# A change to a kernel

A Trainium2 kernel in raw Bass. Each change is traced through the code before it is run; then its result is given, and at the end why.

## The inputs

The reference program's inputs, by name, type and shape:

~~~text
x: float32 [1250, 512]
src: int32 [41250]
dst: int32 [41250]
L0_gnn_W1_l: float32 [512, 512]
L0_gnn_b1: float32 [512]
L0_gnn_W1_r: float32 [512, 512]
L0_gnn_W2_l: float32 [512, 512]
L0_gnn_b2: float32 [512]
L0_gnn_W2_r: float32 [512, 512]
L0_ffn_router_w1: float32 [128, 512]
L0_ffn_router_b1: float32 [128]
L0_ffn_router_w2: float32 [8, 128]
L0_ffn_router_b2: float32 [8]
L0_ffn_norm_s_w: float32 [512]
L0_ffn_norm_s_b: float32 [512]
L0_ffn_norm_t_w: float32 [512]
L0_ffn_norm_t_b: float32 [512]
L0_ffn_sp_in_w: float32 [4, 1536, 512]
L0_ffn_sp_in_b: float32 [4, 1536]
L0_ffn_sp_out_w: float32 [4, 512, 512]
L0_ffn_sp_out_b: float32 [4, 512]
L0_ffn_tq_w: float32 [4, 512, 512]
L0_ffn_tq_b: float32 [4, 512]
L0_ffn_tk_w: float32 [4, 512, 512]
L0_ffn_tk_b: float32 [4, 512]
L0_ffn_tv_w: float32 [4, 512, 512]
L0_ffn_tv_b: float32 [4, 512]
L0_ffn_tp_w: float32 [4, 512, 512]
L0_ffn_tp_b: float32 [4, 512]
L0_ffn_cross_in_w: float32 [1536, 512]
L0_ffn_cross_in_b: float32 [1536]
L0_ffn_cross_out_w: float32 [512, 512]
L0_ffn_cross_out_b: float32 [512]
L0_ffn_norm_mlp_w: float32 [512]
L0_ffn_norm_mlp_b: float32 [512]
L0_ffn_mlp_w1: float32 [2048, 512]
L0_ffn_mlp_b1: float32 [2048]
L0_ffn_mlp_w2: float32 [512, 2048]
L0_ffn_mlp_b2: float32 [512]
~~~

## The kernel

This version passes the check below. Parts that the changes do not touch are left out, as marked.

~~~python
from collections import namedtuple
from contextlib import ExitStack
import concourse.bass as bass
from concourse import mybir
F32 = mybir.dt.float32
F32R = mybir.dt.float32r
BF16 = mybir.dt.bfloat16
I32 = mybir.dt.int32
ALU = mybir.AluOpType
ACT = mybir.ActivationFunctionType
AX = mybir.AxisListType
ds = bass.ds
T, D, H, HD, NEXP = 1250, 512, 8, 64, 4
P = 125
NT = T // P
KC = D // 128
# ... lines 17 to 19 left out
EG = 4
# ... lines 21 to 27 left out
SCALE = float(HD) ** -0.5
# ... lines 29 to 32 left out
DCH = [(0, 418), (418, 416), (834, 416)]
NPC = len(DCH) * KC
G1N = NT + NPC
X_LOADS = [(0, 2), (2, 5), (5, NT)]
# ... lines 37 to 50 stand in the diff
    return 6 + i % 2
def Sems(make, prefix, names):
    names = names.split()
    return namedtuple(prefix, names)(*[make(f"{prefix}_{n}") for n in names])
class Chain:
    def __init__(self, eng, sem, base=0):
        self.eng, self.sem, self.base, self.n = eng, sem, base, 0
    def __call__(self, ins):
        self.n += 1
        ins.then_inc(self.sem, 1)
        self.eng.wait_ge(self.sem, self.base + self.n)
class Attn:
    def __init__(self, turn, causal):
        self.turn, self.causal = turn, causal
        self.S = NT // 2 if causal else NT
# ... lines 66 to 78 left out
        self.qin0 = 32 * H * turn
# ... lines 80 to 95 left out
        for bank, (j0, count) in enumerate(self.spans):
# ... lines 97 to 152 left out
def gnn_ffn_program(nc, x, src, dst, weights, qkv_bias, out_bias, row_bias, ln_cols, mlp_b1,
                    router_w1, router_w2, router_b1, router_b2, out):
    with ExitStack() as ctx:
        def sb(name, shape, dt=F32):
            return ctx.enter_context(nc.sbuf_tensor(name, shape, dt))
        def sem(name):
            return ctx.enter_context(nc.semaphore(name))
        F = sb("F", [128, 22872])
        R = sb("R", [128, 22740], F32R)
        w_raw = sb("w_raw", [128, 2, 512])
        w_hi = sb("w_hi", [128, 4, 512], F32R)
        w_lo = sb("w_lo", [128, 4, 512], F32R)
        TB = sb("TB", [128, 3, 512])
# ... lines 166 to 169 left out
        bcol = sb("bcol", [128, 12])
        bcol_q = sb("bcol_q", [128, 4])
        ocol = sb("ocol", [128, 4])
        lncol = sb("lncol", [128, 6, 4])
        b1col = sb("b1col", [128, 16])
        stats = sb("stats", [128, 2, 6])
        mv = sb("mv", [128, 2, 2])
        sd = sb("sd", [128, 2, 2])
        mr1 = sb("mr1", [128, NT, 2])
# ... lines 179 to 184 stand in the diff
        flags = sb("flags", [1, 2], I32)
        ps = ctx.enter_context(nc.psum_tensor("ps", [128, 8, BANK], F32))
        def flat(a):
            return ps[:, 3 * a:3 * a + 3, :].rearrange("p a b -> p (a b)")
        def rows(a):
            return a.rearrange("p (i f) -> p i f", i=NT)
        def cols(a):
            return a.rearrange("p (k t) -> p k t", k=KC)
        AT = F[:, 0:NT * TA].rearrange("p (h d) -> p h d", h=NT)
        RW = rows(F[:, 12700:17820])
        ZT = cols(F[:, 17872:22872])
# ... lines 196 to 227 left out
        QK = F[:, 0:10000].rearrange("p (j m t) -> p j m t", j=2, m=KC)
        V = rows(F[:, 10000:15120])
        XR = cols(F[:, 10000:15000])
        PW = F[:, 15120:17872].rearrange("p (b t) -> p b t", b=2)
        PB = PW[:, :, 0:T]
# ... lines 233 to 238 stand in the diff
        RT = cols(F[:, 12700:17700])
        ones_sq = F[0:P, 17700:17828]
        SA = F[0:P, 17872:19122]
        RB = F[:, 19122:20372]
        part_sums = F[0:P, 20372:22462]
        scaled = [F[:, 20372 + 418 * i:20790 + 418 * i] for i in range(2)]
        total = [F[:, 21208 + 418 * i:21626 + 418 * i] for i in range(3)]
        x_again = [F[0:P, 17872 + 512 * i:18384 + 512 * i] for i in range(NT - 1)] + [TB[0:P, 0, :]]
        rsum = TB[0:P, 2, 0:4 * NT].rearrange("p (a n) -> p a n", a=2)
        rinv = TB[0:P, 2, 4 * NT:6 * NT]
# ... lines 249 to 255 stand in the diff
        HB = 12096
        AC = [R[0:P, 20240 + 418 * i:20658 + 418 * i] for i in range(5)]
        QSH = [R[:, HB:HB + 1250], R[:, HB + 1250:HB + 2500]]
        QSL = [R[:, HB + 2500:HB + 3750], R[:, HB + 3750:HB + 5000]]
        KS = [R[:, HB + 5000:HB + 6250], R[:, HB + 6250:HB + 7500]]
        VS = [R[0:P, HB + 7500 + 1280 * b:HB + 8780 + 1280 * b].rearrange("p (c n) -> p c n", c=NT) for b in range(2)]
# ... lines 262 to 264 left out
        mask_r = R[0:P, HB + 10500:HB + 10500 + P + 2]
        mask = TB[0:P, 2, 128:128 + P + 2]
# ... lines 267 to 280 left out
                    [:, lo - first:hi - first, i % 2, 0:P])
        deg_d = nc.dram_tensor("deg_d", [NT, P], F32, kind="Internal").ap()
        mm_d = nc.dram_tensor("mm_d", [2, EC], F32, kind="Internal").ap()
# ... lines 284 to 289 stand in the diff
            return eng.snap((widest * 205) >> 12)
        const_ok, small_in, w_split, w_used = (sem(n) for n in ("const_ok", "small_in", "w_split", "w_used"))
        w_in = [sem("w_in0"), sem("w_in1")]
        ln_names = "var std nrm tr ev lk"
# ... lines 294 to 321 stand in the diff
            hi, lo = (v.rearrange("p i (b d) -> p i b d", b=2) for v in views)
            value = rinv.rearrange("p (b i) -> p i b", b=2)[:, i0:i1, :].unsqueeze(3).to_broadcast([P, i1 - i0, 2, HD])
            return hi, lo, value
        block = ctx.enter_context(nc.Block())
        @block.sync
        def _(eng):
            def load_units(unit, count, dram):
                for j in range(count):
                    if not isinstance(unit, int) or unit + j >= 2:
                        eng.wait_ge(w_split, 2 * (unit + j) - 2)
                    eng.dma_start(w_raw[:, j % 2, :], weights[ds(dram + j, 1), :, :].rearrange("a p c -> p (a c)")
                                  ).then_inc(w_in[j % 2], 16)
            def load_row(n, row):
                if n:
                    eng.wait_ge(row_free, n)
                eng.dma_start(brow[0:P, :], row_bias[ds(row, 1), :].to_broadcast([P, D])).then_inc(row_in, 16)
# ... lines 338 to 364 left out
            eng.wait_ge(deg.inv, 3)
# ... lines 366 to 370 left out
            eng.wait_ge(sp["h"].lo, NPC)
            for i in range(NT):
                eng.dma_start(x_again[i], x[i, :, :]).then_inc(xa_in, 16)
            eng.wait_ge(w_split, 30)
            eng.dma_start(w1r, router_w1).then_inc(r.in_, 16)
            eng.dma_start(w2r, router_w2).then_inc(r.in_, 16)
            with eng.Fori(0, NT) as i:
                eng.wait_ge(ysum, i + 1)
                eng.dma_start(x1_d[ds(i, 1), :, :].rearrange("a p f -> p (a f)"),
                              RW[0:P, ds(i, 1), :].rearrange("p a f -> p (a f)")).then_inc(x1_st, 16)
            eng.wait_ge(x1_st, 16 * NT)
            eng.wait_ge(r.i, 2)
# ... lines 383 to 407 stand in the diff
            load_units(UNIT["qt"], 4, e_t * 16 + T0)
            for m in range(4):
# ... lines 410 to 416 stand in the diff
            load_units(UNIT["ut"], 4, e_t * 16 + (T0 + 12))
            eng.wait_ge(A.cut, 26 * H)
# ... lines 419 to 425 stand in the diff
            load_units(UNIT["kc"], 8, C0 + 4)
            eng.wait_ge(pj["qk"].a, 24)
            eng.wait_ge(qc_in, 16)
            load_heads(KC_)
            load_row(4, ROWB["uc"])
            eng.wait_ge(A.cut, 39 * H)
            eng.dma_start(XL[0:P], x1_d.rearrange("i p f -> p i f")).then_inc(xl_in, 16)
# ... lines 433 to 437 left out
            for i in range(NT):
                eng.wait_ge(fin, i + 1)
                eng.dma_start(out[i, :, :], ACC[0:P, i, :]).then_inc(out_st, 16)
            eng.wait_ge(out_st, 16 * NT)
        @block.gpsimd
        def _(eng):
# ... lines 444 to 449 left out
            eng.affine_select(out=ident[:], in_=ident[:], compare_op=ALU.not_equal, fill=1.0, base=0,
                              pattern=[[-1, 128]], channel_multiplier=1).then_inc(const_ok, 1)
# ... lines 452 to 460 left out
            def hi_part(to, a):
                return eng.tensor_tensor(to, a, zero[0:to.shape[0], :].to_broadcast(list(to.shape)), ALU.add)
            def cut_unit(u, s):
# ... lines 464 to 473 left out
                eng.wait_ge(w_split, 2 * u + 1)
                eng.tensor_tensor(w_lo[:, s, :], w_raw[:, s % 2, :], w_hi[:, s, :].bitcast(F32), ALU.subtract
                                  ).then_inc(w_split, 1)
            def cut_units(unit, end):
                for u in range(unit, end):
                    cut_unit(u, u % 4)
            def spread(K, hp):
                q = K.pairs0 + hp
                eng.wait_ge(A.inv, q + 1)
                if hp:
                    eng.wait_ge(A.bc, 3 * q)
                for part in range(2):
                    hi, lo, value = inverse_part(K, part)
                    eng.tensor_tensor(hi, value, zero[0:P, :].unsqueeze(2).unsqueeze(3).to_broadcast(list(hi.shape)),
                                      ALU.add).then_inc(A.ihi, 1)
                    eng.wait_ge(A.ihi, 2 * q + part + 1)
                    eng.tensor_tensor(lo, value, hi.bitcast(F32), ALU.subtract).then_inc(A.ilo, 1)
            def unit_r():
                eng.wait_ge(x1_st, 16 * NT)
# ... lines 493 to 504 stand in the diff
                eng.wait_ge(xl_in, 16)
                for i in range(NT):
                    y = YL[0:P, i, :]
                    eng.tensor_scalar(y, XL[0:P, i, :], mr1[0:P, i, 0:1], mr1[0:P, i, 1:2], ALU.subtract, ALU.mult
                                      ).then_inc(y_norm, 1)
                    eng.wait_ge(y_norm, i + 1)
                    eng.tensor_tensor(y, y, brow[0:P, :], ALU.add).then_inc(y_ready, 1)
                eng.wait_ge(y_ready, NT)
                eng.sem_inc(row_free, 1)
            def ahead(K):
                return 1 if K.causal else 2
            def cut_heads(K):
                for hp in range(H // 2):
                    for b in range(2):
                        n0 = K.cuts0 + 26 * hp + 13 * b
                        eng.wait_ge((A.qin0, A.qin1)[b], K.qin0 + 64 * hp + 64)
                        eng.sem_inc(held, 1)
                        hi_part(QSH[b], QSL[b].bitcast(F32)).then_inc(A.cut, 1)
                        eng.wait_ge(A.cut, n0 + 1)
                        eng.sem_inc(held, 1)
                        for part, sl in enumerate(K_CUTS):
# ... lines 526 to 528 left out
                            eng.wait_ge(A.cut, n0 + 2 + 2 * part)
                            eng.tensor_tensor(keys, keys.bitcast(F32), top_.bitcast(F32), ALU.subtract
                                              ).then_inc(A.cut, 1)
                            eng.wait_ge(A.cut, n0 + 3 + 2 * part)
                            eng.sem_inc(held, 1)
                        hi_part(KS[b][0:64, :], KS[b][0:64, :].bitcast(F32)).then_inc(A.cut, 1)
                        eng.wait_ge(A.cut, n0 + 10)
                        eng.tensor_tensor(QSL[b], QSL[b].bitcast(F32), QSH[b].bitcast(F32), ALU.subtract
                                          ).then_inc(A.cut, 1)
                        eng.wait_ge(A.cut, n0 + 11)
                        if hp:
                            eng.wait_ge(A.pv, K.group((2 * hp + b - 1) * K.G - 1))
                        eng.sem_inc(held, 1)
                        eng.wait_ge(pj["v"].v, NT * (K.turn + 1))
                        vh = V[0:P, :, 128 * hp + 64 * b:128 * hp + 64 * b + 64]
                        eng.tensor_copy(VS[b][:, :, 0:64], vh).then_inc(A.cut, 1)
                        eng.wait_ge(A.cut, n0 + 12)
                        eng.sem_inc(held, 1)
                        eng.tensor_tensor(VS[b][:, :, 64:128], vh, VS[b][:, :, 0:64].bitcast(F32), ALU.subtract
# ... lines 548 to 556 stand in the diff
                eng.wait_ge(A.bc, 3 * (K.pairs0 + H // 2))
            eng.wait_ge(const_ok, 12)
            cut_units(0, 4)
            eng.wait_ge(ln0.tr, NT + 2)
            eng.memset(F[0:P, 0:5120], 0.0).then_inc(at_zero, 1)
            cut_units(4, 8)
            eng.wait_ge(deg.sum, 3)
            cut_units(8, UNIT["qs"])
            eng.wait_ge(xa_in, 16 * NT)
            for i in range(NT):
                eng.wait_ge(pj["g"].v, G1N + NT + i + 1)
# ... lines 568 to 577 stand in the diff
            cut_units(UNIT["uc"] + ahead(KC_), UNIT["mlp"])
            for i in range(NT):
                tk = slice(P * i, P * i + P)
                eng.wait_ge(ln3.ev, i + 3)
                eng.tensor_tensor(X0[0][:, :, tk], ZT[:, :, tk], zero[:, :].unsqueeze(2).to_broadcast([128, KC, P]),
                                  ALU.add).then_inc(sp["m"].hi, 1)
# ... lines 584 to 587 left out
        def _(eng):
            def three(to, ah, al, bh, bl, first, last):
                eng.matmul(to, ah, bh, start=first, stop=False)
                eng.matmul(to, al, bh, start=False, stop=False)
                return eng.matmul(to, ah, bl, start=False, stop=last)
            def turn(L, b, i, source=None):
                eng.wait_ge(L.nrm, i + 1)
                eng.wait_ge(L.ev, i + 1)
# ... lines 596 to 600 left out
            def product_cols(J, unit, X, free, n0=0, k_ready=None, k0=0, last=None, rows=None, tiles=None):
                for m in range(4):
                    eng.wait_ge(w_split, 2 * (unit + m) + 2)
                    if not isinstance(n0, int) or n0 + m >= 2:
                        eng.wait_ge(free, n0 + m - 1)
                    if rows is not None and m < 2:
                        eng.wait_ge(rows[0], rows[1 + m])
                    if last is not None and m < 2:
                        eng.wait_ge(last[0], last[1] - 1 + m)
                    def part(k, lo, n):
                        wk = slice(128 * k, 128 * k + 128)
                        return three(flat(m % 2)[:, lo:lo + n], w_hi[:, m, wk], w_lo[:, m, wk],
                                     X[0][:, k, lo:lo + n], X[1][:, k, lo:lo + n], k == 0, k == KC - 1)
                    if m == 0 and k_ready is not None:
                        for k in range(KC):
                            eng.wait_ge(k_ready, k0 + k + 1)
                            for lo, n in CHUNKS:
                                ins = part(k, lo, n)
                    else:
                        for lo, n in CHUNKS:
                            if m == 0 and tiles is not None:
                                eng.wait_ge(tiles, -(-(lo + n) // P))
                            for k in range(KC):
                                ins = part(k, lo, n)
                    ins.then_inc(w_used, 1)
# ... lines 626 to 645 left out
            def product_rows(J, unit, X, free, n0=0, ready=None, k0=0, again=False, evicted=None,
                             chunks=None, held_at=()):
                for lo, hi in BLOCKS:
                    for k in range(KC):
                        if k == 0 and chunks is not None:
                            eng.wait_ge(chunks, KC * sum(1 for at, n in DCH if at < P * hi))
                        if lo == 0:
                            eng.wait_ge(w_split, 2 * (unit + k) + 2)
                            if ready is not None:
                                eng.wait_ge(ready, k0 + k + 1)
                        for i in range(lo, hi):
                            tk = slice(P * i, P * i + P)
                            if k == 0 and i >= 8:
                                eng.wait_ge(free, n0 + i - 7)
                            elif k == 0 and again:
                                eng.wait_ge(free, n0 - NT + (i + 9 if i < 2 else i + 1))
                            if k == 0 and i in (2, 5) and evicted is not None:
                                eng.wait_ge(evicted[0], evicted[1] - (1 if i == 2 else 0))
                            for tile, came, count in held_at:
                                if k == 0 and i == tile:
                                    eng.wait_ge(came, count)
                            ins = three(ps[0:P, bank_of(i), :], X[0][:, k, tk], X[1][:, k, tk],
                                        w_hi[:, k, :], w_lo[:, k, :], k == 0, k == KC - 1)
                            if k == KC - 1:
                                ins.then_inc(J.ps, 1)
                        if hi == NT and k < KC - 1:
                            ins.then_inc(w_used, 1)
                eng.wait_ge(J.ps, n0 + NT)
                eng.sem_inc(w_used, 1)
# ... lines 675 to 687 left out
            def gather_cols(nlo):
                A = ag[0]
                for c, (lo, n) in enumerate(DCH):
                    for k in range(NT):
# ... lines 692 to 695 left out
                        for m in range(KC):
                            if k == 0 and c:
                                if c == 2:
                                    eng.wait_ge(A.dv, m + 1)
# ... lines 700 to 711 left out
                        if (c, k) in ((0, 4), (0, 7), (1, 7)):
                            d = ((0, 4), (0, 7), (1, 7)).index((c, k))
                            at, count = DCH[d]
                            eng.wait_ge(deg.sum, d + 1)
                            if d == 2:
# ... lines 717 to 722 stand in the diff
                if g >= 4:
                    eng.wait_ge(at_added, g - 3)
                for c in range(EG):
                    ins = eng.matmul(ps[:, g % 4, 0:WK], oh_lo[:, g % RING, c, :], oh_key[:, g % RING, c, :],
# ... lines 727 to 741 left out
            def aggregate(nlo):
                L, A = ln2, ag[1]
# ... lines 744 to 765 left out
            def scores(K, n):
# ... lines 767 to 803 left out
            def values(K, m, lo, hi):
                h = m // K.G
                if lo == 0:
                    last = 2 * m + 1 if not K.causal else h * K.S + min(2 * (m % 3) + 1, K.S - 1)
# ... lines 808 to 819 left out
                if hi >= len(chunks):
                    ins.then_inc(A.pv, 1)
            def spread_inverses(K, pair, j, bank):
                q = K.pairs0 + pair
                eng.wait_ge(A.ilo, 2 * q + (2 if j == 2 else 1))
                if K.turn == 0 and pair == 0 and j == 0:
                    eng.wait_ge(unit_ok, 2)
# ... lines 827 to 829 left out
                    for m in range(2):
                        ins = eng.matmul(to, views[m][:, i - i0, :], ident_r, start=(m == 0), stop=(m == 1))
                ins.then_inc(A.bc, 1)
# ... lines 833 to 839 stand in the diff
                    if n + 1 < K.N:
                        scores(K, n + 1)
                    if K.causal and h and k == 0:
# ... lines 843 to 854 left out
                    if K.broadcast(n) is not None:
                        pair, j, m = K.broadcast(n)
                        eng.wait_ge(A.post, K.group(m))
# ... lines 858 to 884 left out
            product_rows(pj["g"], UNIT["g2l"], X0, pj["g"].v, n0=G1N, chunks=sp["h"].lo,
                         held_at=[(i, ag[0].dv, NPC - 3 + i - 2) for i in range(2, 6)])
            product_rows(pj["g"], UNIT["g2r"], X0, pj["g"].v, n0=G1N + NT, again=True)
            eng.wait_ge(pj["g"].v, G1N + 2 * NT)
            eng.wait_ge(e.ev, 2)
# ... lines 890 to 893 left out
            ins.then_inc(r.tr, 1)
            eng.wait_ge(r.in_, 32)
            eng.wait_ge(r.col, 1)
            for k in range(KC):
                ins = eng.matmul(ps[:, 5, 8:9], w1r[:, 128 * k:128 * k + 128], rt[:, 1 + k:2 + k],
                                 start=(k == 0), stop=(k == KC - 1))
            ins.then_inc(r.h, 1)
# ... lines 901 to 921 stand in the diff
            for i in range(NT + 2):
                if i < NT:
                    product_tile(pj["uc"], i, UNIT["uc"], X1, pj["uc"].v, ready=sp["oc"].lo)
                if i >= 2:
                    j = i - 2
                    eng.wait_ge(ln3.nrm, j + 1)
                    eng.wait_ge(ln3.ev, j + 1)
# ... lines 929 to 931 left out
                    ins.then_inc(ln3.tr, 1)
# ... lines 933 to 942 left out
        def _(eng):
# ... lines 944 to 956 left out
            def bias_cols(J, unit, dst_, bias, scale, n0=0):
                for m in range(4):
                    eng.wait_ge(w_used, unit + m + 1)
                    eng.activation(dst_[:, m, :], flat(m % 2)[:, 0:T], ACT.Identity, bias=bias[:, m:m + 1],
                                   scale=scale).then_inc(J.a, 1)
            def attend(K):
                def exponentials(n):
# ... lines 964 to 967 left out
                    for part, (i, at, blocks, first) in enumerate(K.parts(n)):
                        u = NT * (h % 2) + i
                        ins = eng.activation(PW[0:P, n % 2, P * first:P * first + P * blocks],
                                             flat(n % 2)[0:P, at:at + P * blocks], ACT.Exp,
                                             bias=ngm[0:P, 2 * (n % 2) + part:2 * (n % 2) + part + 1],
# ... lines 973 to 1020 left out
            def aggregate():
                A, L = ag[1], ln2
# ... lines 1023 to 1041 left out
            def squares(g):
                if g >= 2:
                    eng.wait_ge(lo_ready, g - 1)
                for c in range(EA):
                    ins = eng.activation(sq_lo[:, g % 2, c, :], iota_b[:, 0:128], ACT.Square,
                                         bias=loT[:, EG * g + c:EG * g + c + 1])
                ins.then_inc(lo_sq, 1)
            def one_hots(g):
# ... lines 1050 to 1052 left out
                eng.activation(oh_lo[:, g % RING, 0:EA, :].rearrange("p g c -> p (g c)"),
                               sq_lo[:, g % 2, :, :].rearrange("p g c -> p (g c)"), ACT.Relu,
                               bias=ones[0:P, 0:1], scale=-1.0).then_inc(lo_ready, 1)
# ... lines 1056 to 1068 left out
            def rectified(q):
                (lo, n), m = DCH[q // KC], q % KC
                eng.wait_ge(G.cnt, q + 1)
                eng.activation(X0[0][:, m, lo:lo + n], total[q % 3][:, 0:n], ACT.Relu).then_inc(sp["h"].hi, 1)
            for c, (lo, n) in enumerate(DCH):
                for k in range(NT):
# ... lines 1075 to 1077 left out
                    eng.activation(AC[s % 4][:, 0:n], AT[0:P, k, lo:lo + n], ACT.Copy).then_inc(G.hi, 1)
# ... lines 1079 to 1084 left out
            eng.wait_ge(r.tr, 1)
            eng.activation(rt[:, 1:5], ps[:, 5, 0:4], ACT.Copy, scale=1.0 / T).then_inc(r.col, 1)
            eng.wait_ge(small_in, 80)
            eng.wait_ge(r.h, 1)
# ... lines 1089 to 1096 stand in the diff
                cut_hi(S, lambda k: ZT[:, k, :], X, False)
            def out_hi(J, n0, X=X0):
# ... lines 1099 to 1122 stand in the diff
            for i in range(NT + 2):
                if i < NT:
                    eng.wait_ge(ln3.var, i + 1)
                    eng.activation(sd[0:P, i % 2, 0:1], mv[0:P, i % 2, 1:2], ACT.Sqrt, bias=eps_t[0:P, :]
                                   ).then_inc(ln3.std, 1)
                if i >= 2:
                    j = i - 2
                    eng.wait_ge(ln3.tr, j + 3)
# ... lines 1131 to 1133 left out
                    ins.then_inc(ln3.ev, 1)
            def mlp(q):
                for m in range(4):
                    eng.wait_ge(w_used, 8 * q + (UNIT["mlp"] + m + 1))
# ... lines 1138 to 1145 left out
        def _(eng):
# ... lines 1147 to 1149 left out
            link = Chain(eng, e.lk)
# ... lines 1151 to 1202 left out
            def cut_lo(S, get, X):
                for k in range(KC):
                    eng.wait_ge(S.hi, k + 1)
                    eng.tensor_tensor(X[1][:, k, :], get(k), X[0][:, k, :].bitcast(F32), ALU.subtract).then_inc(S.lo, 1)
# ... lines 1207 to 1228 left out
            def row_bias(J, dst_, n0, i, at=bank_of):
# ... lines 1230 to 1237 left out
            def aggregate(nlo):
                A, L = ag[1], ln2
# ... lines 1240 to 1245 left out
                def residual(i):
# ... lines 1247 to 1377 left out
            sum_link = Chain(eng, deg.lk)
# ... lines 1379 to 1453 left out
            link = Chain(eng, r.lk)
            link(eng.tensor_tensor(rt[0:1, 24:32], ps[0:1, 5, 16:24], rt[0:1, 8:16], ALU.add))
            for j in range(2):
                lg = rt[0:1, 24 + 4 * j:28 + 4 * j]
                link(eng.tensor_reduce(out=rt[0:1, 32:33], in_=lg, op=ALU.max, axis=AX.X))
                link(eng.scalar_tensor_tensor(out=rt[0:1, 36:40], in0=lg, scalar=rt[0:1, 32:33], in1=rt[0:1, 16:20],
# ... lines 1460 to 1467 stand in the diff
                    eng.wait_ge(A.scores, K.super(n))
                    for part, (_, at, blocks, _) in enumerate(K.parts(n)):
                        ins = eng.tensor_reduce(out=ngm[0:P, 2 * (n % 2) + part:2 * (n % 2) + part + 1],
                                                in_=flat(n % 2)[0:P, at:at + P * blocks], op=ALU.max, axis=AX.X,
                                                negate=True)
                    ins.then_inc(A.negmax, 1)
                def probs_lo(n):
                    for bank, part, lo, hi in K.runs[n % K.S]:
                        j0 = K.spans[bank][0]
                        eng.wait_ge(A.hi, K.run(n, bank))
                        eng.tensor_tensor(probs_run(K, n, 1, part, lo, hi),
                                          ps[0:P, 3 * (n % 2) + bank, P * (lo - j0):P * (hi - j0)]
                                          .rearrange("p (c t) -> p c t", c=hi - lo),
                                          probs_run(K, n, 0, part, lo, hi).bitcast(F32), ALU.subtract).then_inc(A.lo, 1)
                def output(m):
                    h = m // K.G
                    b = h % 2
                    eng.wait_ge(A.bot, K.group(m))
# ... lines 1486 to 1531 left out
            def out_val(J, unit, n0, residual=False, X=X0):
                for m in range(4):
                    eng.wait_ge(w_used, unit + m + 1)
                    if residual:
                        ins = eng.scalar_tensor_tensor(out=PB[:, m % 2, :], in0=flat(m % 2)[:, 0:T],
                                                       scalar=ocol[:, m:m + 1], in1=XR[:, m, :], op0=ALU.add, op1=ALU.add)
                    else:
                        ins = eng.tensor_scalar(PB[:, m % 2, :], flat(m % 2)[:, 0:T], ocol[:, m:m + 1], None, ALU.add)
                    ins.then_inc(J.v, 1)
                    eng.wait_ge(J.a, n0 + m + 1)
                    eng.tensor_tensor(X[1][:, m, :], PB[:, m % 2, :], X[0][:, m, :].bitcast(F32), ALU.subtract
                                      ).then_inc(J.t, 1)
            eng.wait_ge(small_in, 80)
# ... lines 1545 to 1568 stand in the diff
            J = pj["uc"]
            c = Chain(eng, ln3.lk)
            def attended(i):
                y = YL[0:P, i, :]
                eng.wait_ge(y_ready, i + 1)
                eng.wait_ge(J.ps, i + 1)
                eng.tensor_tensor(y, ps[0:P, 6 + i % 2, :], y, ALU.add).then_inc(J.v, 1)
                eng.wait_ge(J.v, i + 1)
                stat(ln3, i % 2, y, c)
            def normed(i):
# ... lines 1579 to 1581 left out
                eng.wait_ge(ln3.tr, i + 1)
                eng.tensor_scalar(TB[0:P, b, :], YL[0:P, i, :], mv[0:P, b, 0:1], sd[0:P, b, 1:2],
                                  ALU.subtract, ALU.mult).then_inc(ln3.nrm, 1)
# ... lines 1585 to 1603 left out
                eng.tensor_tensor(ACC[0:P, i, :], ACC[0:P, i, :], brow[0:P, :], ALU.add).then_inc(pj["m2"].a, 1)
# ... lines 1605 to 1632 left out
            for i in range(NT):
                eng.wait_ge(J2.ps, NT * q + i + 1)
                eng.tensor_tensor(ACC[0:P, i, :], ps[0:P, bank_of(i), :], ACC[0:P, i, :], ALU.add).then_inc(fin, 1)
                eng.wait_ge(fin, i + 1)
                eng.sem_inc(J2.v, 1)
def kernel(**inputs):
# ... lines 1639 to 1643 left out
    def by_rows(w):
        return w.T.reshape(-1, 128, w.shape[0]).reshape(-1, 128, 512)
    def by_blocks(w):
        return w.reshape(-1, 128, KC, 128).transpose(0, 3, 2, 1).reshape(-1, 128, 512)
    def by_cols(b):
        return b.reshape(-1, 128).T
    units = [(by_blocks if n == "L0_gnn_W1_r" else by_rows)(a[n])
# ... lines 1651 to 1668 stand in the diff
        "dst": a["dst"],
        "weights": np.concatenate(units),
        "qkv_bias": np.stack(qkv),
        "out_bias": np.stack(outs),
        "row_bias": np.stack(row_bias),
# ... lines 1674 to 1692 left out
~~~

## The check

Each version is built for the chip and then run in the instruction-level simulator with its race detector on. The run must end, and the outputs must be finite and agree with the reference within bounds. A version can fail by a data race, a semaphore race, a deadlock, NaN or inf, wrong values, a read of memory that it has not written, or a refusal by the build. The simulator fills memory that was never written with NaN and refuses most reads of bytes that still belong to an earlier tile.

## Change 1, to the kernel above

~~~diff
--- before.py
+++ after.py
@@ -37,14 +37,15 @@
 HG = NT // 2
 NQ = 4
 BLOCKS = [(0, 3), (3, 6), (6, NT)]
-ORDER = ["g1l", "g1r", "g2l", "g2r", "qs", "ks", "vs", "us", "qc", "qt", "kt", "vt", "ut", "kc", "vc", "uc"]
+ORDER = ["g1l", "g1r", "g2l", "g2r", "qs", "ks", "vs", "qo", "qt", "kt", "vt", "ut", "kc", "vc", "uc"]
 UNIT = {n: 4 * i for i, n in enumerate(ORDER)}
 UNIT["mlp"] = 4 * len(ORDER)
 G0, S0 = 0, 16
 T0 = S0 + 16 * NEXP
 C0 = T0 + 16 * NEXP
 M0 = C0 + 16
-ROWB = dict(g1=0, g2=1, vs=2, vt=2 + NEXP, vc=2 + 2 * NEXP, uc=3 + 2 * NEXP, m2=4 + 2 * NEXP)
+N0 = M0 + 32
+ROWB = dict(g1=0, g2=1, vs=2, vt=2 + NEXP, vc=2 + 2 * NEXP, uc=3 + 2 * NEXP, m2=4 + 2 * NEXP, us=5 + 2 * NEXP)
 def bank_of(i):
     return (6 + i) % 8
 def pair_bank(i):
@@ -179,6 +180,7 @@
         rcnt = sb("rcnt", [128, NT, 1])
         rt = sb("rt", [128, 48])
         b1g = rt[:, 40:44]
+        bq_add = rt[:, 44:48]
         eps_t = sb("eps_t", [128, 1])
         zero = sb("zero", [128, 1])
         idx_i = sb("idx_i", [1, 2], I32)
@@ -233,6 +235,12 @@
         ACC = rows(F[:, 0:5120])
         XL = rows(F[:, 4880:10000])
         YL = V
+        w_cut = [[R[:, 10000 + 4096 * p + 2048 * n:12048 + 4096 * p + 2048 * n].rearrange("p (j c) -> p j c", j=KC)
+                  for n in range(2)] for p in range(2)]
+        w_two = [F[:, 5000 + 2048 * n:7048 + 2048 * n].rearrange("p (j c) -> p j c", j=KC) for n in range(2)]
+        w_nat = F[:, 10000:12048].rearrange("p (j c) -> p j c", j=KC)
+        us_row, us_by = F[:, 12048:12560], F[:, 12560:13072]
+        w_comp = F[:, 15120:17168].rearrange("p (k e) -> p k e", k=KC)
         w1r = w_raw[:, 0, :]
         w2r = F[:, 17820:17828]
         y_sum = brow[0:P, :]
@@ -249,7 +257,7 @@
         ngm = TB[0:P, 2, 64:68]
         comb = [TB[0:HD, b, 0:504] for b in range(2)]
         X0 = (cols(R[:, 0:5000]), cols(R[:, 5000:10000]))
-        X1 = (cols(R[:, 10000:15000]), cols(R[:, 15000:20000]))
+        X1 = (cols(R[:, 12096:17096]), cols(R[:, 17096:22096]))
         Y = (rows(R[:, 10000:15120]), rows(R[:, 15120:20240]))
         AS = [[R[0:P, 20240 + 1250 * p + 625 * h:20240 + 1250 * p + 625 * h + 625]
                .rearrange("p (c d) -> p c d", c=5) for h in range(2)] for p in range(2)]
@@ -284,6 +292,7 @@
         x1_d = nc.dram_tensor("x1_d", [NT, P, D], F32, kind="Internal").ap()
         zt_d = nc.dram_tensor("zt_d", [128, KC, T], F32, kind="Internal").ap()
         xt_d = nc.dram_tensor("xt_d", [128, KC, T], F32, kind="Internal").ap()
+        wq_d = nc.dram_tensor("wq_d", [KC, 128, D], F32, kind="Internal").ap()
         qc_d = nc.dram_tensor("qc_d", [128, KC, T], F32, kind="Internal").ap()
         def passes(eng):
             widest = eng.value_load(flags[0:1, 1:2], min_val=0, max_val=T - 1)
@@ -294,28 +303,29 @@
         ln0, ln2, ln3 = (Sems(sem, n, ln_names) for n in ("lnx", "lnz", "lnm"))
         y_norm, y_ready = sem("y_norm"), sem("y_ready")
         x_in = [sem(f"x_in{i}") for i in range(3)]
+        comp = Sems(sem, "comp", "in_ row hi lo ps ev st")
         deg = Sems(sem, "deg", "lk sum ps free inv mem")
         sp = {n: Sems(sem, "cut_" + n, names) for n, names in
               dict(x="hi lo", h="hi lo", s="val hi lo", os="hi lo", t="val hi lo st0 st1", ot="hi lo", oc="hi lo",
                    m="hi lo").items()}
         pj = {n: Sems(sem, "prod_" + n, names) for n, names in
               dict(g="ps a v", qk="a", v="ps v", u="a v t", uc="ps v", m1="a v t", m2="ps a v").items()}
-        A = Sems(sem, "att", "qin0 qin1 cut scores negmax exp tr hi lo pv inv ihi ilo bc bot post norm lk")
+        A = Sems(sem, "att", "qin0 qin1 cut scores negmax exp tr hi lo pv inv ihi ilo bc bot post norm")
         KS_, KT_, KC_ = Attn(0, False), Attn(1, True), Attn(2, False)
         KT_.after(KS_)
         KC_.after(KT_)
-        ag = [Sems(sem, f"agg{n}", "hi lo pe cnt dv") for n in range(2)]
+        ag = [Sems(sem, f"agg{n}", names) for n, names in enumerate(("hi lo pe cnt dv", "hi lo pe dv"))]
         e = Sems(sem, "edge", "in_ lk tr mm mmd mmi base flags ev")
         key_ready, lo_sq, lo_ready, oh_used, at_zero, at_added = (
             sem(n) for n in ("key_ready", "lo_sq", "lo_ready", "oh_used", "at_zero", "at_added"))
         far = Sems(sem, "far", "lk ready used added")
         at_done = sem("at_done")
         r = Sems(sem, "router", "in_ sums tr col h he l i lk")
-        bcol_in = [sem(f"bcol_in{i}") for i in range(4)]
-        ocol_in = [sem(f"ocol_in{i}") for i in range(2)]
-        row_in, row_free, xr_in, qc_st, qc_in, zt_in, x1_st, fin, out_st, biasq, mask_ok, ysum, xa_in, x_sum, xl_in, zt_st, held = (
+        bcol_in = sem("bcol_in")
+        ocol_in = sem("ocol_in")
+        row_in, row_free, xr_in, qc_st, qc_in, zt_in, x1_st, fin, out_st, biasq, ysum, xa_in, x_sum, xl_in, zt_st, held = (
             sem(n) for n in ("row_in", "row_free", "xr_in", "qc_st", "qc_in", "zt_in", "x1_st", "fin", "out_st",
-                             "biasq", "mask_ok", "ysum", "xa_in", "x_sum", "xl_in", "zt_st", "held"))
+                             "biasq", "ysum", "xa_in", "x_sum", "xl_in", "zt_st", "held"))
         unit_ok, acc_ok = sem("unit_ok"), sem("acc_ok")
         def inverse_part(K, part):
             i0, i1, views = spread_views(K)[part]
@@ -383,25 +393,34 @@
             e_s = eng.value_load(idx_i[0:1, 0:1], min_val=0, max_val=NEXP - 1)
             load_units(UNIT["qs"], 2, e_s * 16 + S0)
             e_t = eng.value_load(idx_i[0:1, 1:2], min_val=0, max_val=NEXP - 1)
-            eng.dma_start(bcol[:], qkv_bias[ds(e_s, 1), :, :].rearrange("a p c -> p (a c)")).then_inc(bcol_in[0], 16)
-            eng.dma_start(ocol[:], out_bias[ds(e_s, 1), :, :].rearrange("a p c -> p (a c)")).then_inc(ocol_in[0], 16)
+            eng.dma_start(bcol[:], qkv_bias[ds(e_s, 1), :, :].rearrange("a p c -> p (a c)")).then_inc(bcol_in, 16)
             load_row(1, e_s + ROWB["vs"])
+            eng.dma_start(w_two[0], weights[ds(e_s * 16 + (S0 + 12), KC), :, :].rearrange("j p c -> p j c")
+                          ).then_inc(comp.in_, 16)
+            eng.dma_start(w_two[1], weights[C0:C0 + KC, :, :].rearrange("j p c -> p j c")).then_inc(comp.in_, 16)
             load_units(UNIT["qs"] + 2, 2, e_s * 16 + (S0 + 2))
+            eng.dma_start(us_row, row_bias[ds(e_s + ROWB["us"], 1), :].to_broadcast([128, D])).then_inc(comp.row, 16)
+            eng.dma_start(w_nat, weights[N0:N0 + KC, :, :].rearrange("j p c -> p j c")).then_inc(comp.row, 16)
             eng.dma_start(zt_d, ZT).then_inc(zt_st, 16)
-            load_units(UNIT["ks"], 8, e_s * 16 + (S0 + 4))
+            load_units(UNIT["ks"], 6, e_s * 16 + (S0 + 4))
+            eng.wait_ge(comp.ev, KC)
+            eng.dma_start(wq_d.rearrange("k p e -> p k e"), w_comp).then_inc(comp.st, 16)
+            load_units(UNIT["ks"] + 6, 2, e_s * 16 + (S0 + 10))
             eng.wait_ge(pj["qk"].a, 8)
             eng.wait_ge(zt_st, 16)
             load_heads(KS_)
-            load_units(UNIT["us"], 4, e_s * 16 + (S0 + 12))
-            load_units(UNIT["qc"], 4, C0)
-            eng.dma_start(bcol[:], qkv_bias[2 * NEXP, :, :]).then_inc(bcol_in[1], 16)
+            eng.wait_ge(comp.st, 16)
+            for m in range(4):
+                u = UNIT["qo"] + m
+                eng.wait_ge(w_split, 2 * u - 2)
+                eng.dma_start(w_raw[:, u % 2, :].rearrange("p (k o) -> p k o", k=KC),
+                              wq_d[:, :, 128 * m:128 * m + 128].rearrange("k p o -> p k o")).then_inc(w_in[u % 2], 16)
+            eng.dma_start(bcol[:], qkv_bias[2 * NEXP, :, :]).then_inc(bcol_in, 16)
             load_row(2, e_t + ROWB["vt"])
             eng.wait_ge(sp["os"].lo, KC)
             eng.wait_ge(zt_st, 16)
             eng.dma_start(ZT, zt_d).then_inc(zt_in, 16)
-            eng.wait_ge(pj["u"].v, 4)
-            eng.dma_start(ocol[:], out_bias[ds(e_t + NEXP, 1), :, :].rearrange("a p c -> p (a c)")
-                          ).then_inc(ocol_in[1], 16)
+            eng.dma_start(ocol[:], out_bias[ds(e_t, 1), :, :].rearrange("a p c -> p (a c)")).then_inc(ocol_in, 16)
             for k in range(KC):
                 eng.wait_ge(sp["t"].val, k + 1)
                 eng.dma_start(xt_d[:, k, :], PB[:, k % 2, :]).then_inc((sp["t"].st0, sp["t"].st1)[k % 2], 16)
@@ -410,7 +429,7 @@
                 eng.wait_ge(pj["qk"].a, 9 + m)
                 eng.dma_start(qc_d[:, m, :], QK[:, 0, m, :]).then_inc(qc_st, 16)
             eng.dma_start(bcol[:], qkv_bias[ds(e_t + NEXP, 1), :, :].rearrange("a p c -> p (a c)")
-                          ).then_inc(bcol_in[2], 16)
+                          ).then_inc(bcol_in, 16)
             load_units(UNIT["kt"], 8, e_t * 16 + (T0 + 4))
             eng.wait_ge(pj["qk"].a, 20)
             load_heads(KT_)
@@ -419,7 +438,7 @@
             eng.wait_ge(sp["t"].st0, 32)
             eng.wait_ge(sp["t"].st1, 32)
             eng.dma_start(XR, xt_d).then_inc(xr_in, 16)
-            eng.dma_start(bcol[:], qkv_bias[2 * NEXP, :, :]).then_inc(bcol_in[3], 16)
+            eng.dma_start(bcol[:], qkv_bias[2 * NEXP, :, :]).then_inc(bcol_in, 16)
             load_row(3, ROWB["vc"])
             eng.wait_ge(qc_st, 16 * 4)
             eng.dma_start(QK[:, 0, :, :], qc_d).then_inc(qc_in, 16)
@@ -493,12 +512,12 @@
                 hi_part(ident_r[:, 0:P], ident[0:P, 0:P]).then_inc(unit_ok, 1)
                 eng.tensor_tensor(ident_r[:, P:P + 1], zero[0:P, :], zero[0:P, :], ALU.add).then_inc(unit_ok, 1)
                 eng.wait_ge(ln2.tr, NT + 2)
-                eng.memset(mask, 0.0).then_inc(mask_ok, 1)
-                eng.wait_ge(mask_ok, 1)
+                eng.memset(mask, 0.0).then_inc(unit_ok, 1)
+                eng.wait_ge(unit_ok, 3)
                 eng.affine_select(out=mask[:, 1:P + 1], in_=mask[:, 1:P + 1], compare_op=ALU.is_ge, fill=-1e30, base=0,
-                                  pattern=[[-1, P]], channel_multiplier=1).then_inc(mask_ok, 1)
-                eng.wait_ge(mask_ok, 2)
-                hi_part(mask_r, mask).then_inc(mask_ok, 1)
+                                  pattern=[[-1, P]], channel_multiplier=1).then_inc(unit_ok, 1)
+                eng.wait_ge(unit_ok, 4)
+                hi_part(mask_r, mask).then_inc(unit_ok, 1)
             def residual_rows():
                 eng.wait_ge(A.cut, 39 * H)
                 eng.wait_ge(row_in, 16 * 5)
@@ -548,9 +567,9 @@
                                           ).then_inc(A.cut, 1)
                     if hp:
                         if hp == 1:
-                            eng.wait_ge(w_used, UNIT[("us", "ut", "uc")[K.turn]])
+                            eng.wait_ge(w_used, UNIT[("qo", "ut", "uc")[K.turn]])
                         spread(K, hp - 1)
-                u = UNIT[("us", "ut", "uc")[K.turn]]
+                u = UNIT[("qo", "ut", "uc")[K.turn]]
                 cut_units(u, u + ahead(K))
                 if K.turn == 2:
                     residual_rows()
@@ -568,10 +587,10 @@
                 eng.sem_inc(held, 1)
                 rw = RW[0:P, i, :]
                 eng.tensor_tensor(rw, rw, x_again[i], ALU.add).then_inc(x_sum, 1)
-            cut_units(UNIT["qs"], UNIT["us"])
+            cut_units(UNIT["qs"], UNIT["qo"])
             unit_r()
             cut_heads(KS_)
-            cut_units(UNIT["us"] + ahead(KS_), UNIT["ut"])
+            cut_units(UNIT["qo"] + ahead(KS_), UNIT["ut"])
             cut_heads(KT_)
             cut_units(UNIT["ut"] + ahead(KT_), UNIT["uc"])
             cut_heads(KC_)
@@ -717,6 +736,15 @@
                                 eng.wait_ge(A.dv, 1)
                             eng.matmul(ps[:, (7, 6, 0)[d], 0:count], ones_sq, SA[:, at:at + count],
                                        start=True, stop=True).then_inc(deg.ps, 1)
+            def composite(k):
+                eng.wait_ge(comp.lo, 2)
+                if k >= 2:
+                    eng.wait_ge(comp.ev, k - 1)
+                dk = slice(128 * k, 128 * k + 128)
+                for j in range(KC):
+                    ins = three(ps[:, pair_bank(k), :], w_cut[0][0][:, j, dk], w_cut[1][0][:, j, dk],
+                                w_cut[0][1][:, j, :], w_cut[1][1][:, j, :], j == 0, j == KC - 1)
+                ins.then_inc(comp.ps, 1)
             def group(g):
                 eng.wait_ge(lo_ready, g + 1)
                 eng.wait_ge(key_ready, g + 1)
@@ -833,7 +861,7 @@
             def attend(K):
                 if K.causal:
                     eng.wait_ge(unit_ok, 1)
-                    eng.wait_ge(mask_ok, 3)
+                    eng.wait_ge(unit_ok, 5)
                 scores(K, 0)
                 for n in range(K.N + 2):
                     h, k = divmod(n, K.S)
@@ -901,21 +929,21 @@
             eng.wait_ge(r.he, 1)
             eng.matmul(ps[0:1, 5, 16:24], rt[:, 5:6], w2r, start=True, stop=True).then_inc(r.l, 1)
             product_cols(pj["qk"], UNIT["qs"], X0, pj["qk"].a, n0=0, k_ready=sp["s"].lo)
+            for k in range(KC):
+                composite(k)
             product_cols(pj["qk"], UNIT["ks"], X0, pj["qk"].a, n0=4)
-            product_rows(pj["v"], UNIT["vs"], X0, pj["v"].v, n0=0 * NT, evicted=(pj["qk"].a, 8))
+            product_rows(pj["v"], UNIT["vs"], X0, pj["v"].v, n0=0 * NT, evicted=(pj["qk"].a, 8), held_at=[(0, comp.ev, KC)])
             eng.wait_ge(pj["v"].v, 0 * NT + 8)
             attend(KS_)
-            product_cols(pj["u"], UNIT["us"], X0, pj["u"].v, k_ready=sp["os"].lo)
-            product_cols(pj["qk"], UNIT["qc"], X1, pj["qk"].a, n0=8, k_ready=pj["u"].t,
-                         last=(pj["u"].v, 4))
+            product_cols(pj["qk"], UNIT["qo"], X1, pj["qk"].a, n0=8, k_ready=sp["os"].lo)
             product_cols(pj["qk"], UNIT["qt"], X0, pj["qk"].a, n0=12, k_ready=sp["t"].lo)
             product_cols(pj["qk"], UNIT["kt"], X0, pj["qk"].a, n0=16)
             product_rows(pj["v"], UNIT["vt"], X0, pj["v"].v, n0=1 * NT, evicted=(pj["qk"].a, 20))
             eng.wait_ge(pj["v"].v, 1 * NT + 8)
             attend(KT_)
-            product_cols(pj["u"], UNIT["ut"], X1, pj["u"].v, n0=4, k_ready=sp["ot"].lo)
-            product_cols(pj["qk"], UNIT["kc"], X0, pj["qk"].a, n0=20, k_ready=pj["u"].t, k0=4,
-                         last=(pj["u"].v, 8))
+            product_cols(pj["u"], UNIT["ut"], X1, pj["u"].v, k_ready=sp["ot"].lo)
+            product_cols(pj["qk"], UNIT["kc"], X0, pj["qk"].a, n0=20, k_ready=pj["u"].t,
+                         last=(pj["u"].v, 4))
             product_rows(pj["v"], UNIT["vc"], X0, pj["v"].v, n0=2 * NT, evicted=(pj["qk"].a, 24))
             eng.wait_ge(pj["v"].v, 2 * NT + 8)
             attend(KC_)
@@ -1089,8 +1117,16 @@
             eng.activation(rt[:, 5:6], ps[:, 5, 8:9], ACT.Gelu, bias=rt[:, 0:1]).then_inc(r.he, 1)
             cut_hi(sp["s"], lambda k: PB[:, k % 2, :], X0, True)
             eng.wait_ge(biasq, 1)
-            bias_cols(pj["qk"], UNIT["qs"], QK[:, 0], bcol_q, SCALE)
+            for m in range(4):
+                eng.wait_ge(w_used, UNIT["qs"] + m + 1)
+                eng.activation(QK[:, 0, m, :], flat(m % 2)[:, 0:T], ACT.Identity, bias=bcol_q[:, m:m + 1],
+                               scale=SCALE).then_inc(pj["qk"].a, 1)
+                if m in (1, 2):
+                    eng.wait_ge(comp.in_, 32)
+                    eng.activation(w_cut[0][m - 1], w_two[m - 1], ACT.Copy).then_inc(comp.hi, 1)
+            eng.wait_ge(comp.lo, 2)
             bias_cols(pj["qk"], UNIT["ks"], QK[:, 1], bcol[:, 4:8], 1.0)
+            eng.wait_ge(comp.st, 16)
             attend(KS_)
             def cut_out(S, K, X=X1):
                 eng.wait_ge(A.norm, 3 * (K.pairs0 + H // 2))
@@ -1099,24 +1135,27 @@
                 for m in range(4):
                     eng.wait_ge(J.v, n0 + m + 1)
                     eng.activation(X[0][:, m, :], PB[:, m % 2, :], ACT.Copy).then_inc(J.a, 1)
-            cut_out(sp["os"], KS_, X0)
-            out_hi(pj["u"], 0, X1)
+            cut_out(sp["os"], KS_)
+            def temporal_hi(k):
+                eng.wait_ge(sp["t"].val, k + 1)
+                eng.activation(X0[0][:, k, :], PB[:, k % 2, :], ACT.Copy).then_inc(sp["t"].hi, 1)
+            eng.wait_ge(biasq, 2)
             for m in range(4):
-                eng.wait_ge(sp["t"].val, m + 1)
-                eng.activation(X0[0][:, m, :], PB[:, m % 2, :], ACT.Copy).then_inc(sp["t"].hi, 1)
-                if m == 0:
-                    eng.wait_ge(biasq, 2)
-                eng.wait_ge(w_used, UNIT["qc"] + m + 1)
+                if m >= 2:
+                    temporal_hi(m)
+                eng.wait_ge(w_used, UNIT["qo"] + m + 1)
                 eng.activation(QK[:, 0, m, :], flat(m % 2)[:, 0:T], ACT.Identity, bias=bcol_q[:, m:m + 1],
                                scale=SCALE).then_inc(pj["qk"].a, 1)
+                if m < 2:
+                    temporal_hi(m)
             eng.wait_ge(biasq, 3)
             eng.wait_ge(qc_st, 16 * 4)
             bias_cols(pj["qk"], UNIT["qt"], QK[:, 0], bcol_q, SCALE)
             bias_cols(pj["qk"], UNIT["kt"], QK[:, 1], bcol[:, 4:8], 1.0)
             attend(KT_)
             cut_out(sp["ot"], KT_)
-            out_hi(pj["u"], 4)
-            eng.wait_ge(bcol_in[3], 16)
+            out_hi(pj["u"], 0)
+            eng.wait_ge(bcol_in, 64)
             bias_cols(pj["qk"], UNIT["kc"], QK[:, 1], bcol[:, 4:8], 1.0)
             attend(KC_)
             cut_out(sp["oc"], KC_)
@@ -1460,8 +1499,8 @@
                                               op0=ALU.is_equal, op1=ALU.mult))
                 link(eng.tensor_reduce(out=rt[0:1, 33:34], in_=rt[0:1, 36:40], op=ALU.max, axis=AX.X))
                 eng.tensor_scalar(idx_i[0:1, j:j + 1], rt[0:1, 33:34], -1.0, 4.0, ALU.mult, ALU.add).then_inc(r.i, 1)
-            def scaled_bias(n, came):
-                eng.wait_ge(came, 16)
+            def scaled_bias(came):
+                eng.wait_ge(bcol_in, came)
                 eng.tensor_scalar(bcol_q[:], bcol[:, 0:4], SCALE, None, ALU.mult).then_inc(biasq, 1)
             def attend(K):
                 def greatest(n):
@@ -1545,24 +1584,32 @@
             eng.wait_ge(r.h, 1)
             eng.wait_ge(x1_st, 16 * NT)
             cut_affine(sp["s"], 0, 1, X0)
-            scaled_bias(1, bcol_in[0])
+            scaled_bias(16)
+            for n in range(2):
+                eng.wait_ge(comp.hi, n + 1)
+                eng.tensor_tensor(w_cut[1][n], w_two[n], w_cut[0][n].bitcast(F32), ALU.subtract).then_inc(comp.lo, 1)
+            for k in range(KC):
+                eng.wait_ge(comp.ps, k + 1)
+                eng.tensor_scalar(w_comp[:, k, :], ps[:, pair_bank(k), :], 1.0, None, ALU.mult).then_inc(comp.ev, 1)
+            eng.wait_ge(comp.row, 32)
+            for m in range(4):
+                sum_link(eng.tensor_tensor(us_by, w_nat[:, m, :], us_row, ALU.mult))
+                sum_link(eng.tensor_reduce(out=bq_add[:, m:m + 1], in_=us_by, op=ALU.add, axis=AX.X))
             rows_bias(pj["v"], V, 0 * NT, 2)
-            link = Chain(eng, A.lk)
             attend(KS_)
-            cut_lo(sp["os"], lambda k: ZT[:, k, :], X0)
-            eng.wait_ge(ocol_in[0], 16)
-            out_val(pj["u"], UNIT["us"], 0, X=X1)
-            scaled_bias(2, bcol_in[1])
+            cut_lo(sp["os"], lambda k: ZT[:, k, :], X1)
+            eng.wait_ge(bcol_in, 32)
+            sum_link(eng.tensor_tensor(bq_add, bcol[:, 0:4], bq_add, ALU.add))
+            eng.tensor_scalar(bcol_q[:], bq_add, SCALE, None, ALU.mult).then_inc(biasq, 1)
             eng.wait_ge(zt_in, 16)
-            eng.wait_ge(pj["u"].t, 4)
             cut_affine(sp["t"], 2, 3, X0, stored=True)
-            scaled_bias(3, bcol_in[2])
+            scaled_bias(48)
             rows_bias(pj["v"], V, 1 * NT, 3)
             attend(KT_)
             cut_lo(sp["ot"], lambda k: ZT[:, k, :], X1)
-            eng.wait_ge(ocol_in[1], 16)
+            eng.wait_ge(ocol_in, 16)
             eng.wait_ge(xr_in, 16)
-            out_val(pj["u"], UNIT["ut"], 4, residual=True)
+            out_val(pj["u"], UNIT["ut"], 0, residual=True)
             rows_bias(pj["v"], V, 2 * NT, 4)
             attend(KC_)
             cut_lo(sp["oc"], lambda k: ZT[:, k, :], X1)
@@ -1651,18 +1698,19 @@
              for n in ("L0_gnn_W1_l", "L0_gnn_W1_r", "L0_gnn_W2_l", "L0_gnn_W2_r")]
     for n in range(NEXP):
         w = f["sp_in_w"][n]
-        units += [by_blocks(w[0:D]), by_blocks(w[D:2 * D]), by_rows(w[2 * D:]), by_blocks(f["sp_out_w"][n])]
+        units += [by_blocks(w[0:D]), by_blocks(w[D:2 * D]), by_rows(w[2 * D:]), f["sp_out_w"][n].reshape(-1, 128, D)]
     for n in range(NEXP):
         units += [by_blocks(f["tq_w"][n]), by_blocks(f["tk_w"][n]), by_rows(f["tv_w"][n]), by_blocks(f["tp_w"][n])]
     w = f["cross_in_w"]
-    units += [by_blocks(w[0:D]), by_blocks(w[D:2 * D]), by_rows(w[2 * D:]), by_rows(f["cross_out_w"])]
-    units += [by_blocks(f["mlp_w1"]), by_rows(f["mlp_w2"])]
+    units += [by_rows(w[0:D]), by_blocks(w[D:2 * D]), by_rows(w[2 * D:]), by_rows(f["cross_out_w"])]
+    units += [by_blocks(f["mlp_w1"]), by_rows(f["mlp_w2"]), w[0:D].reshape(-1, 128, D)]
     qkv = [by_cols(f["sp_in_b"][n]) for n in range(NEXP)]
     qkv += [by_cols(np.concatenate([f["tq_b"][n], f["tk_b"][n], f["tv_b"][n]])) for n in range(NEXP)]
     qkv += [by_cols(f["cross_in_b"])]
-    outs = [by_cols(f["sp_out_b"][n]) for n in range(NEXP)] + [by_cols(f["tp_b"][n]) for n in range(NEXP)]
+    outs = [by_cols(f["tp_b"][n]) for n in range(NEXP)]
     row_bias = [a["L0_gnn_b1"], a["L0_gnn_b2"]] + [f["sp_in_b"][n][2 * D:] for n in range(NEXP)]
     row_bias += [f["tv_b"][n] for n in range(NEXP)] + [f["cross_in_b"][2 * D:], f["cross_out_b"], f["mlp_b2"]]
+    row_bias += [f["sp_out_b"][n] for n in range(NEXP)]
     data = {
         "x": a["x"].reshape(NT, P, D),
         "src": a["src"],
~~~

### Trace

1. Hunks in order.
- ORDER drops `us` and `qc` and adds `qo` at unit 28. `N0` and row 13 (`us`) are new.
- `bq_add` is rt 44:48.
- New views are `w_cut` R 10000:18192, `w_two` F 5000:9096, `w_nat` F 10000:12048, `us_row` F 12048:12560, `us_by` F 12560:13072 and `w_comp` F 15120:17168. X1 moves to R 12096:22096.
- `wq_d` is added. Semaphores: `comp` has seven; A.lk, ag[1].cnt, three bcol_in, one ocol_in and mask_ok go.
- Sync loads the two weights, stores w_comp and loads `qo` from wq_d.
- Pool counts the mask on unit_ok and renames units.
- PE adds `composite` in pair_bank, and `qo` replaces two products.
- ACT cuts w_two and waits for comp.st. DVE cuts lo, evicts and forms bq_add. The host repacks weights and biases.

2. Algebra. Is the composite the right matrix in the right layout? w_two[0][p,j,e] = Wo[128j+p, e], from the natural reshape. w_two[1][p,j,o] = Wq[o,128j+p], from `by_rows(w[0:D])` at C0. `composite(k)` contracts over 128j+p, giving row e=128k+p, column o: the sum of Wo[c,e]Wq[o,c]. That is (Wq Wo)[o,e]. The reload puts W[128m+o,128k+p] at w_raw[p,k,o], exactly the by_blocks order [m,p,k,o]. The bias: w_nat[p,m,c] = Wq[128m+p,c], times bo, reduced over c, plus bq, times SCALE. Correct.

3. Indices. Row list: 2+4+4+3=13 rows, then four; `us=5+8=13`, maximum 16 of 17. Weights: mlp gives 16+16 units, so N0=M0+32 is right. The e_s slice has maximum start 48+28=76 and ends at 80=T0. outs now holds four entries, indexed by e_t. Semaphores: plus seven, minus 1+1+3+1+1=7, no growth.

4. First use of F 5000:9096. The DMA follows `wait_ge(r.i, 2)` and x1_st in full. The printed AT reads by ACT come before `r.tr`, which feeds the router and so r.i. ACT writes QK[:,1] (the same bytes) only after `eng.wait_ge(comp.lo, 2)`, and DVE's subtraction is the last w_two reader. QK[:,0] ends at 5000. No overlap in time.

5. us_by reaches into RW (12700 up). DVE has waited `x1_st, 16 * NT`, so the store has read RW. rows_bias then overwrites V on DVE itself after the last sum_link wait. w_nat and us_row arrive under one semaphore with `wait_ge(comp.row, 32)`, the full sum of two DMAs, as the DMA rule of the Trainium skill (DMA: Bandwidth & Descriptors) demands. comp.in_ likewise waits for 32.

6. w_comp lies on PB. Are the s cuts still reading PB? PE enters composite after qs, which waited sp.s.lo to 4. Each lo waits for its hi, so both readers are finished. Later ACT writes PW in attend(KS_), after `eng.wait_ge(comp.st, 16)`. The store waits comp.ev 4.

7. w_cut in R. ACT writes at m=1 and m=2 of qs; w_used 18 comes after the earlier PE products, so Y and the aggregation operands have been read. Next writers of those bytes: load_heads waits pj.qk.a 8, after the ks matmuls, which follow composite on PE. The Trainium skill (TensorE: Matmul & The Clock Gate) says matmuls complete in program order, so w_cut is free.

8. PSUM. composite k uses banks 6,7,6,7; k=2 waits comp.ev 1, k=3 waits 2. Before k=0, the g2r tiles in 6 and 7 were evicted (pj.g.v full), and the transposes feeding ZT precede s.lo. vs tile 0 goes to bank 6, held for comp.ev 4; tile 1 in bank 7 follows it. qs and ks use banks 0-5. No engine pair meets in a bank.

9. Can it hang? Sync issues w_two before units 18,19. The six ks units end with unit 25 waiting w_split 48, meaning units to 23 cut; slot 3 needs unit 19 used, i.e. qs finished. qs m=3 needs qk.a 2, given before ACT's first w_two wait. Then `wait_ge(comp.ev, KC)` needs hi from ACT, lo from DVE, four composites and DVE evictions, none needing units 26,27. Sync stores, then loads 26 (w_split 50) and 27 (52). qo: u=28 waits 54, u=31 waits 60. Pool cuts 28,29 in cut_heads, 30,31 afterwards. w_in parity is u%2, matching j%2. It progresses.

10. bcol_in shared. DMA 2 is issued after qk.a 8, which follows biasq 1 and bcol_in 16. DMA 3 follows qk.a 12, hence biasq 2 and 32. DMA 4 follows qk.a 20, hence biasq 3 and 48. Each wait names one set of increments. bcol_q is rewritten for biasq 3 only after DMA 3, so after ACT's last qo read.

11. qo product. m=0 waits qk.a 7 and os.lo, so attention has left flat(0) and flat(1); m=2 waits 9, m=3 waits 10. qt m=0 waits 11. ut restarts at n0=0: m=0,1 have no free wait but wait ot.lo, after attention; m=2 waits u.v 1. kc has last (u.v,4): 3 and 4, right.

12. ACT order in qo: evict 0, t0, evict 1, t1, t2, evict 2, t3, evict 3. t2 needs PB[0] stored; sync issues these stores after zt_in's DMA, with nothing from qo's evictions in between. X0 may be written while qo runs, since qo reads X1. ZT is reloaded only after os.lo 4.

13. X1 to 22096. VS ends at 22156 and mask_r starts at 22596. cut_out waits all A.norm before writing over head buffers. Hidden lines 262-264 place ident_r and KT; any in the upper gap would start at 22156 or past it. The MLP's use of R is not shown.

14. unit_ok: Pool increments 1..5, and the mask steps wait for 3 and 4. PE asks 2 in turn 0, and 5 before causal work. The increments come from one queue, which the Trainium skill (PSUM) calls strict FIFO.

15. Removed names. DVE's `link = Chain(eng, A.lk)` goes; any hidden link call in attend would fall on the r.lk chain, whose count continues on the same engine, so its waits stay exact. A hidden use of ag[1].cnt cannot be seen. sum_link continues deg.lk on DVE; its new calls each wait. bq_add and us_by are thereby ordered.

16. Forecast. No fault was found. The riskiest access is w_comp over PB, closed for ACT by `eng.wait_ge(comp.st, 16)`. The remaining doubt is in unseen users of the shifted X1 range and of the removed names. A pass is expected.

Verdict before the run: it passes the check (chance of passing: 83 in 100).

### Result

The version passed the check. It also gave the right result on a Trainium2 chip.

## Why change 1 passed

A near version failed with a data race:

~~~text
PsumBankConflict: PSUM bank conflict (core 0): PE WRITE(ps) and the earlier DVE READ(ps) both use PSUM bank 6, partitions 0-31, and nothing orders them: the earlier instruction is DVE instruction #541 and engine PE is only synchronized with DVE instructions through #540.
Prior Instruction I-19827 : DVE TensorScalarPtr wait:S[comp_ps]>=3 out=[dt.float32@F_set+16144:[[22872, 128], [1, 512]]] in=[dt.float32@ps_set+3072:[[4096, 128], [1, 512]], 1] op0=AluOpType.mult reverse0=False op1=AluOpType.bypass reverse1=False apply_transpose=False is_tensor_scalar_addr=False is_scalar_tensor_tensor=False is_tensor_tensor_scan=False negate_second_output=False  update:S[comp_ev]++1
[cut]
~~~

From that version to this one:

~~~diff
--- before.py
+++ after.py
@@ -933,5 +933,5 @@
                 composite(k)
             product_cols(pj["qk"], UNIT["ks"], X0, pj["qk"].a, n0=4)
-            product_rows(pj["v"], UNIT["vs"], X0, pj["v"].v, n0=0 * NT, evicted=(pj["qk"].a, 8))
+            product_rows(pj["v"], UNIT["vs"], X0, pj["v"].v, n0=0 * NT, evicted=(pj["qk"].a, 8), held_at=[(0, comp.ev, KC)])
             eng.wait_ge(pj["v"].v, 0 * NT + 8)
             attend(KS_)
~~~

The easiest place to break is the hand-over of PSUM bank 6 from the composite product to the `vs` product. `composite(k)` alternates banks and, of the evictions, waits only `comp.ev, k - 1` (from k=2 on), so the last composite has PE wait for `comp.ev` 2. Nothing there covers the evictions of k=2 and k=3. The `ks` product between uses banks 0 to 5, and its ACT evictions wait for `comp.lo`, not for `comp.ev`. `evicted=(pj["qk"].a, 8)` acts at tiles 2 and 5 only, while `bank_of(0)` is 6.

The passing version adds `held_at=[(0, comp.ev, KC)]`: PE waits for all four evictions before tile 0. Tile 1 in bank 7 follows on the same queue.

The near version lacked that argument. Its message shows the DVE eviction waiting `comp_ps` >= 3 and reading ps+3072, which is 6 x 512, so bank 6. It writes F+16144 = 15120 + 1024, so k=2. PE was synchronized only through #540, likely the k=1 eviction. The writing PE instruction is not named; it is likely the first matmul of `vs` tile 0.

The deciding rule, that engines must be ordered per bank and quadrant, stands in the message and in the PSUM page of the Trainium skill. This version also gave the right result on the chip.

The trace in hindsight. The forecast was right. Step 8 decided it: it found the waits `comp.ev` 1 and 2, then the hold of `vs` tile 0 for `comp.ev` 4, and bank 7 behind it. Step 16 named w_comp over PB as the riskiest access, whereas the near run broke at the bank hand-over closed in step 8. The banks 6,7,6,7 follow from the printed body of `pair_bank`, `return 6 + i % 2`; the near message confirms 6 for k=2. Step 9 rested on left-out lines of `cut_unit`, and steps 13 and 15 left hidden users of R, `link` and `cnt` open. The pass and the chip result show no fault there for this version.

To carry over. When a new PSUM product with two rotating banks is inserted between existing products, check that the next writer of each of its banks waits for the last evictions, since the rotation's own waits stop two evictions short.
